# A change to a kernel

A Trainium2 kernel in raw Bass. Each change is traced through the code before it is run; then its result is given, and at the end why.

## The reference

~~~python
import numpy as np
import jax
import jax.numpy as jnp
def _softmax(x, axis=-1):
    return jax.nn.softmax(x, axis=axis)
def _gelu(x):
    return jax.nn.gelu(x, approximate=True)
def _silu(x):
    return jax.nn.silu(x)
def _sigmoid(x):
    return jax.nn.sigmoid(x)
def _layernorm(x, axis=-1, eps=1e-05):
    m = jnp.mean(x, axis=axis, keepdims=True)
    v = jnp.var(x, axis=axis, keepdims=True)
    return (x - m) / jnp.sqrt(v + eps)
def _scatter_add(tgt, idx, src, axis=0):
    return tgt.at[idx].add(src)
def _segment_sum(src, seg, n):
    return jax.ops.segment_sum(src, seg, n)
kernel_name = 'mk_adj_preln_d1_adj_r2_481446'
def setup_inputs(seed: int=0):
    np.random.seed(seed)
    _w = jnp.asarray
    def _rec_inputs():
        import jax
        import jax.numpy as jnp
        _gk = jax.random.key(seed)
        x = 7.22e-05 + 1 * jax.random.normal(jax.random.fold_in(_gk, 1), (64, 128, 1024), jnp.float32)
        _a = jax.random.bernoulli(jax.random.fold_in(_gk, 2), 0.125, (128, 128))
        _a = jnp.logical_or(_a, jnp.swapaxes(_a, -1, -2))
        _a = jnp.logical_or(_a, jnp.eye(128, dtype=bool))
        _af = _a.astype(jnp.float32)
        _af = _af * jax.random.uniform(jax.random.fold_in(_gk, 3), (128, 128), jnp.float32, 0.05, 0.27663)
        adj = _af
        return (x, adj)
    x, adj = _rec_inputs()
    def _L0_gnn_setup():
        import jax, jax.numpy as jnp
        import numpy as np
        N, B, T = (1024, 16, 128)
        key = jax.random.key(seed)
        k1, k2, k3, k4 = jax.random.split(key, 4)
        x = jax.random.normal(k1, (B, T, N), dtype=jnp.float32)
        weight = jax.random.normal(k2, (T, T), dtype=jnp.float32) * (1.0 / np.sqrt(T))
        bias = jax.random.normal(k3, (T,), dtype=jnp.float32) * 0.01
        u = jax.random.uniform(k4, (N * N, 2), dtype=jnp.float32, minval=1e-06, maxval=1.0 - 1e-06)
        gumbel = -jnp.log(-jnp.log(u))
        return {'x': x, 'weight': weight, 'bias': bias, 'gumbel': gumbel}
    _L0_gnn_all = _L0_gnn_setup()
    _L0_gnn_in = {k: v for k, v in _L0_gnn_all.items() if k in ('bias', 'gumbel')}
    del _L0_gnn_all
    return {'x': x, 'adj': adj, 'L0_gnn_bias': _L0_gnn_in['bias'], 'L0_gnn_gumbel': _L0_gnn_in['gumbel']}
def reference(x, adj, L0_gnn_bias, L0_gnn_gumbel):
    import jax
    import jax.numpy as jnp
    def _L0_gnn_ref(x, weight, bias, gumbel):
        import jax, jax.numpy as jnp
        import numpy as np
        N, B, T = (1024, 16, 128)
        xp = jnp.transpose(x, (2, 0, 1))
        n = xp.shape[0]
        xs = jax.lax.stop_gradient(xp)
        x_avg = xs.mean(axis=1)
        x_norm = x_avg / jnp.maximum(jnp.linalg.norm(x_avg, axis=-1, keepdims=True), 1e-12)
        sim = (x_norm @ x_norm.T + 1.0) * 0.5
        sim_flat = sim.reshape(-1)
        score0 = sim_flat + gumbel[:, 0]
        score1 = 1.0 - sim_flat + gumbel[:, 1]
        adj = (score0 > score1).astype(xp.dtype).reshape(n, n)
        adj_sym = jnp.clip(adj + adj.T, 0.0, 1.0)
        nmask = jnp.clip(adj_sym + jnp.eye(n, dtype=xp.dtype), 0.0, 1.0)
        common = nmask @ nmask.T
        max_common = common.max()
        valid = adj_sym * (common > 1.0).astype(xp.dtype) > 0
        struct = jnp.where(valid, common / max_common * common, 0.0)
        W = adj * struct
        deg = W.sum(axis=0)
        dinv = jnp.where(deg > 0, deg ** (-0.5), 0.0)
        Wn = dinv[:, None] * W * dinv[None, :]
        xw = jnp.einsum('nbt,to->nbo', xp, weight)
        out = jnp.einsum('sd,sbt->dbt', Wn, xw) + bias
        return jnp.transpose(out, (1, 2, 0))
    h = jnp.maximum(_layernorm(x, axis=-1), 0.0)
    x = x + _L0_gnn_ref(h, adj, L0_gnn_bias, L0_gnn_gumbel)
    return x
_drawn_inputs = setup_inputs
def setup_inputs(seed=0):
    import zlib
    import numpy as np
    out = dict(_drawn_inputs(seed))
    spreads = {}
    factors = {'L0_gnn_bias': 8.0, 'L0_gnn_gumbel': 3.781}
    for name, (base, spread) in spreads.items():
        noise = np.random.default_rng([zlib.crc32(name.encode()), seed]).standard_normal(out[name].shape)
        drawn = base * np.exp(spread * noise) if base else spread * noise
        out[name] = jnp.asarray(drawn.astype(out[name].dtype))
    for name, factor in factors.items():
        out[name] = (out[name] * factor).astype(out[name].dtype)
    return out
~~~

## The kernel

This version passes the check below. Parts that the changes do not touch are left out, as marked.

~~~python
from contextlib import ExitStack
import concourse.bass as bass
from concourse import mybir
ALU = mybir.AluOpType
ACT = mybir.ActivationFunctionType
F32 = mybir.dt.float32
F32R = mybir.dt.float32r
BF16 = mybir.dt.bfloat16
F16 = mybir.dt.float16
I32 = mybir.dt.int32
AX_X = mybir.AxisListType.X
RMAX = bass.bass_isa.ReduceOp.max
ds = bass.ds
EPS = 1e-5
NORM_MIN = 1e-12
DEG_MIN = 1e-6
H_SCALE = 1024.0
# ... lines 18 to 23 stand in the diff
    S = N // P
    H = N // 2
    G = 4
    RING = 4
# ... lines 28 to 33 stand in the diff
    gumbel_rows = gumbel.rearrange("(c p n) k -> p c n k", p=P, n=N)
    bias_col = bias.rearrange("(t a) -> t a", a=1)
    with ExitStack() as ctx:
        top = [16512]
        def place(offset, name, shape, dtype):
            return nc.alloc_sbuf_tensor_at(name, shape, dtype, offset=offset)
        def region(size):
            start = top[0]
            top[0] += size
            return start
        def keep(name, shape, dtype=F32):
            size = 1
            for s in shape[1:]:
                size *= s
            return place(region(-(-size * (2 if dtype in (BF16, F16) else 4) // 32) * 32), name, shape, dtype)
        def sem(name):
            return ctx.enter_context(nc.semaphore(name))
        ROW = 4 * N
# ... lines 52 to 58 stand in the diff
        w_lo = keep("w_lo", [P, P], F16)
        w_max = keep("w_max", [P, 1])
        w_pow = keep("w_pow", [P, 1])
        w_pow_inv = keep("w_pow_inv", [P, 1])
        unscale = keep("unscale", [P, 1])
        bias_sb = keep("bias_sb", [P, 1])
# ... lines 65 to 77 left out
        norms = keep("norms", [P, B // G, 2, G])
# ... lines 79 to 84 left out
        inv_norm = keep("inv_norm", [P, S])
        degree = keep("degree", [P, S])
# ... lines 87 to 89 left out
        dinv_out = keep("dinv_out", [P, S])
        self_common = keep("self_common", [P, S])
# ... lines 92 to 131 stand in the diff
        w_hi_ready = sem("w_hi_ready")
        w_lo_ready = sem("w_lo_ready")
# ... lines 134 to 139 left out
        noise_pool = sem("noise_pool")
        noise_dve = sem("noise_dve")
# ... lines 142 to 159 left out
        row_done = sem("row_done")
        wide_ready = sem("wide_ready")
# ... lines 162 to 165 left out
        adj_t_ready = sem("adj_t_ready")
# ... lines 167 to 169 left out
        self_ready = sem("self_ready")
        square_all = sem("square_all")
# ... lines 172 to 180 stand in the diff
        x2_in = [sem(f"x2_in{k}") for k in range(XB)]
        h_ready = sem("h_ready")
        h_hi_ready = sem("h_hi_ready")
# ... lines 184 to 194 stand in the diff
                return pairs[:, c]
            return x1[:, (c - 2) // 2, c % 2 * 2:c % 2 * 2 + 2].rearrange("p q n -> p (q n)").rearrange(
                "p (n k) -> p n k", k=2)
# ... lines 198 to 203 stand in the diff
        @block.sync
        def _(sp):
            def load_pair(start, k, pair):
                sp.dma_start(x1[:, k, 2 * pair:2 * pair + 2], x_btn[:, ds(start, 2), :]).then_inc(x1_in[k][pair], 16)
# ... lines 208 to 213 left out
            with sp.Fori(1, STEPS) as j:
                for k in range(RING):
                    g = (j - 1) * RING + k
                    for pair in range(2):
                        sp.wait_ge(pair_summed[pair], g + 1)
                        if pair == 0:
                            sp.wait_ge(share_summed, g + 1)
                        load_pair((g + RING) * G + 2 * pair, k, pair)
            for c in range(S):
                if c >= 2:
                    done = B // G - RING + (c - 2) // 2 + 1
                    sp.wait_ge(pair_summed[c % 2], done)
# ... lines 226 to 245 stand in the diff
            pool.memset(ones[:], 1.0).then_inc(consts_ready, 1)
            pool.memset(zeros[:], 0.0).then_inc(consts_ready, 1)
            pool.wait_ge(consts_zero, 1)
            pool.affine_select(out=ident[:], in_=ident[:], compare_op=ALU.not_equal, fill=1.0, base=0,
# ... lines 250 to 257 left out
            with pool.Fori(0, STEPS) as j:
                for k in range(RING):
# ... lines 260 to 272 left out
                    pool.tensor_tensor(newton_c[:], c_three[:], newton_b[:], ALU.subtract).then_inc(newton_step, 1)
                    pool.wait_ge(newton_step, 6 * g + 5)
                    pool.tensor_tensor(scale, newton_c[:], inv0[:], ALU.mult).then_inc(newton_step, 1)
                    pool.wait_ge(newton_step, 6 * g + 6)
                    pool.tensor_tensor(shift, neg_mean[:], scale, ALU.mult).then_inc(affine_ready, 1)
                    pool.wait_ge(h1_ready, g * G + 1)
# ... lines 279 to 315 stand in the diff
            act.copy(w_hi[:], ps[:, Y, 0:P]).then_inc(w_hi_ready, 1)
            def stdev_of(g):
                act.wait_ge(var_eps_ready, g + 1)
                act.activation(stdev[:], var_eps[:], ACT.Sqrt).then_inc(stdev_ready, 1)
            def h1(g, k, q):
                act.activation(x1[:, k, q], x1[:, k, q], ACT.Relu, scale=affine[:, k % 2, 0, q:q + 1],
                               bias=affine[:, k % 2, 1, q:q + 1]).then_inc(h1_ready, 1)
# ... lines 323 to 333 left out
            for k in range(RING):
                h1_group(STEPS - 1, k, last=(k == RING - 1))
            act.wait_ge(sum_done, 1)
            act.activation(avg_sq[:], ps[:, SUM], ACT.Square, scale=1.0 / (B * H_SCALE)).then_inc(avg_sq_ready, 1)
# ... lines 338 to 363 stand in the diff
            for s in range(S):
                act.wait_ge(self_ready, s + 1)
                if s >= 2:
# ... lines 367 to 393 stand in the diff
                dve.reciprocal(inv, root).then_inc(sem_, 1)
                dve.wait_ge(sem_, n0 + 1)
                dve.tensor_tensor(tmp[0], inv, inv, ALU.mult).then_inc(sem_, 1)
                dve.wait_ge(sem_, n0 + 2)
                dve.tensor_tensor(tmp[1], tmp[0], v, ALU.mult).then_inc(sem_, 1)
# ... lines 399 to 449 left out
            make_noise(dve, 1, noise_dve)
            make_noise(dve, 3, noise_dve)
            dve.wait_ge(sumsq_done, 1)
            dve.tensor_scalar(col_v[:], ps[:, COLS, 0:S], NORM_MIN ** 2, None, ALU.max).then_inc(col_v_ready, 1)
# ... lines 454 to 460 stand in the diff
            dve.wait_ge(avg_ready, 1)
            dve.tensor_tensor(feats[:], avg[:], ps[:, ROWS], ALU.mult).then_inc(feats_ready, 1)
            for s in range(S):
                dve.wait_ge((noise_pool, noise_dve)[s % 2], s // 2 + 1)
                dve.wait_ge(sim_done, s + 1)
                dve.tensor_tensor(adj[:, s], ps[:, s % 2], noise[:, s], ALU.is_gt).then_inc(adj_ready, 1)
            for s in range(S):
                node = slice(s * P, s * P + P)
# ... lines 469 to 476 left out
            def drop_single(s):
                node = slice(s * P, s * P + P)
                dve.wait_ge(square_all, s + 1)
                dve.scalar_tensor_tensor(out=square[:, s % 2, node], in0=square[:, s % 2, node], scalar=1.0,
                                         in1=square[:, s % 2, node], op0=ALU.is_gt,
                                         op1=ALU.mult).then_inc(square_ready, 1)
# ... lines 483 to 500 stand in the diff
            dve.wait_ge(col_step, 6)
            dve.reciprocal(inv_max[:], max_common[:]).then_inc(col_step, 1)
            dve.wait_ge(col_step, 7)
            dve.wait_ge(degree_ready, S)
            dve.tensor_scalar(degree_n[:], degree[:], inv_max[:, 0:1], None, ALU.mult).then_inc(col_step, 1)
# ... lines 506 to 509 left out
            refine(col_v[:], col_sqrt[:], col_inv[:], cols, inv_norm[:], col_step, 9)
# ... lines 511 to 553 stand in the diff
                pe.transpose(ps[:, Y, 0:P], src, ident[:]).then_inc(w_turned, 1)
            pe.wait_ge(consts_ready, 4)
            for half in range(2):
# ... lines 557 to 561 left out
            with pe.Fori(0, STEPS) as j:
                for k in range(RING):
                    g = j * RING + k
                    for q in range(1, G):
                        pe.wait_ge(h1_ready, g * G + q + 1)
                        for half in range(2):
                            mm = pe.matmul(ps[:, SUM, half * H:half * H + H], ident[:],
# ... lines 569 to 572 left out
            for half in range(2):
                mm = pe.matmul(ps[:, SUM, half * H:half * H + H], ident[:], share[:, half * H:half * H + H],
                               start=False, stop=True)
            mm.then_inc(sum_done, 1)
            pe.wait_ge(avg_sq_ready, 1)
# ... lines 578 to 589 stand in the diff
                    pe.wait_ge(adj_ready, s - 1)
                for half in range(2):
                    mm = pe.matmul(ps[:, s % 2, half * H:half * H + H], feats[:, s * P:s * P + P],
                                   feats[:, half * H:half * H + H], start=True, stop=True)
                mm.then_inc(sim_done, 1)
            def transpose_edges(s):
                if s >= 2:
                    pe.wait_ge(adj_t_ready, s - 1)
                for d in range(S):
                    mm = pe.matmul(ps[:, 2 + s % 2, d * P:d * P + P], adj[:, d, s * P:s * P + P], ident_bf[:],
                                   start=True, stop=True)
                mm.then_inc(sym_done, 1)
            def common_step(s, c):
                for half in range(2):
                    mm = pe.matmul(ps[:, s % 2, half * H:half * H + H], nmask[:, c, s * P:s * P + P],
# ... lines 605 to 610 left out
            for c in range(S):
                pe.wait_ge(nmask_ready, c + 1)
                common_step(0, c)
# ... lines 614 to 674 stand in the diff
    import numpy as _np
# ... lines 676 to 691 left out
~~~

## The check

Each version is built for the chip and then run in the instruction-level simulator with its race detector on. The run must end, and the outputs must be finite and agree with the reference within bounds. A version can fail by a data race, a semaphore race, a deadlock, NaN or inf, wrong values, a read of memory that it has not written, or a refusal by the build. The simulator fills memory that was never written with NaN and refuses most reads of bytes that still belong to an earlier tile.

## Change 1, to the kernel above

~~~diff
--- before.py
+++ after.py
@@ -18,6 +18,13 @@
 W_TOP = 2.0 ** 14
 W_MIN = 1e-30
 EXPONENT = 0x7F800000
+B11, B21, B22, T3, T2, T1, T4 = range(7)
+P1, P6, P2, P5, P7, P3, P4 = range(7)
+RIGHT = (B11, T2, B21, T1, T3, B22, T4)
+BANKS = 4
+A11, A12, A21, A22, S1, S2 = range(6)
+LEFT = (A11, S2, A12, S1, A21, A12, A22)
+NUM = 7
 def gnn_program(nc, x, weight, bias, gumbel, out):
     B, T, N = x.shape
     P = 128
@@ -28,6 +35,10 @@
     STEPS = B // G // RING
     CHUNKS_STEP = S // STEPS
     XB = 4
+    PAIRS = B // 2
+    KS = S // 2
+    LAST = KS - 1
+    assert S % 2 == 0 and B >= 4 * XB
     assert T == P and B % (G * RING) == 0 and S % STEPS == 0 and CHUNKS_STEP == 2 and B % XB == 0
     x_btn = x.rearrange("b t n -> t b n")
     out_btn = out.rearrange("b t n -> t b n")
@@ -52,7 +63,6 @@
         ident = keep("ident", [P, P])
         ident_bf = keep("ident_bf", [P, P], BF16)
         ones = keep("ones", [P, P])
-        zeros = keep("zeros", [P, H])
         w_in = keep("w_in", [P, P])
         w_cols = keep("w_cols", [P, P])
         w_hi = keep("w_hi", [P, P], F16)
@@ -92,40 +102,49 @@
         all_common = keep("all_common", [P, S])
         max_common = keep("max_common", [P, 1])
         inv_max = keep("inv_max", [P, 1])
-        a = region(RING * G * ROW)
-        x1 = place(a, "x1", [P, RING, G, N], F32)
-        W_hi = place(a, "W_hi", [P, S, N], F32R)
-        W_lo = place(a + S * ROW, "W_lo", [P, S, N], F32R)
-        b_ = region(S * ROW)
-        noise = place(b_, "noise", [P, S, N], F32)
-        y = place(b_, "y", [P, N], F32)
-        y_hi = place(b_ + ROW, "y_hi", [P, 2, N], F32R)
-        y_lo = place(b_ + 3 * ROW, "y_lo", [P, 2, N], F32R)
-        scaled = place(b_ + 5 * ROW, "scaled", [P, 2, N], F32)
-        adj_t = place(b_ + 4 * ROW, "adj_t", [P, S, N], BF16)
-        c_ = region(4 * ROW)
-        pairs = place(c_, "pairs", [P, 2, N, 2], F32)
-        square = place(c_, "square", [P, 2, N], F32)
-        weights = place(c_ + 2 * ROW, "weights", [P, 2, N], F32)
-        adj = place(region(S * N * 2), "adj", [P, S, N], BF16)
-        nmask = place(region(S * N * 2), "nmask", [P, S, N], BF16)
-        x2 = place(region(XB * ROW), "x2", [P, XB, N], F32)
-        hs = region(ROW)
-        share = place(hs, "share", [P, N], F32)
-        h = place(hs, "h", [P, N], F32)
-        h_hi = place(region(ROW // 2), "h_hi", [P, N], F16)
-        h_lo = place(region(ROW // 2), "h_lo", [P, N], F16)
-        g_ = region(4 * ROW)
-        avg = place(g_, "avg", [P, N], F32)
-        avg_sq = place(g_ + ROW, "avg_sq", [P, N], F32)
-        feats = place(g_ + 2 * ROW, "feats", [P, N], F32)
-        result = place(g_, "result", [P, 2, N], F32)
-        products = place(g_ + 2 * ROW, "products", [P, N], F32)
-        dinv_row = place(g_ + 2 * ROW, "dinv_row", [P, N], F32)
-        wide = place(g_ + 3 * ROW, "wide", [P, S, P], F32)
+        r = region(28 * ROW)
+        x1 = place(r, "x1", [P, RING, G, N], F32)
+        noise = place(r + 16 * ROW, "noise", [P, S, N], F32)
+        pairs = place(r + 24 * ROW, "pairs", [P, 2, N, 2], F32)
+        right_hi = place(r, "right_hi", [P, KS, NUM, H], F32R)
+        right_lo = place(r + 14 * ROW, "right_lo", [P, KS, NUM, H], F32R)
+        first_low0 = place(r + 21 * ROW // 2, "first_low0", [P, N], F16)
+        first_high1 = place(r + 11 * ROW, "first_high1", [P, N], F16)
+        first_low1 = place(r + 23 * ROW // 2, "first_low1", [P, N], F16)
+        first_h = place(r + 49 * ROW // 2, "first_h", [P, N], F32)
+        first_high0 = place(r + 51 * ROW // 2, "first_high0", [P, N], F16)
+        q = region(22 * ROW)
+        share = place(q, "share", [P, N], F32)
+        adj_t = place(q, "adj_t", [P, S, N], BF16)
+        adj = place(q + 4 * ROW, "adj", [P, S, N], BF16)
+        left = place(q, "left", [P, NUM, 2, H], F32R)
+        wide = [place(q + row * ROW, f"wide{row}", [P, S, P], F32) for row in (11, 6)]
+        zeros = place(q + 8 * ROW, "zeros", [P, H], F32)
+        avg = place(q + 8 * ROW, "avg", [P, N], F32)
+        avg_sq = place(q + 9 * ROW, "avg_sq", [P, N], F32)
+        feats = place(q + 10 * ROW, "feats", [P, N], F32)
+        nmask = place(q + 8 * ROW, "nmask", [P, S, N], BF16)
+        y = place(q + 8 * ROW, "y", [P, 6, H], F32)
+        u = place(q + 11 * ROW, "u", [P, 2, H], F32)
+        square = place(q + 12 * ROW, "square", [P, 2, N], F32)
+        h_hi = place(q + 12 * ROW, "h_hi", [P, 2, N], F16)
+        h_lo = place(q + 13 * ROW, "h_lo", [P, 2, N], F16)
+        products = place(q + 14 * ROW, "products", [P, N], F32)
+        h = place(q + 14 * ROW, "h", [P, N], F32)
+        edges = [place(start, f"edges{k}", [P, 2, 2, H], F32) for k, start in enumerate((r + 12 * ROW, q + 15 * ROW))]
+        sums = [place(start, f"sums{k}", [P, 4, H], F32) for k, start in enumerate((r + 26 * ROW, q + 17 * ROW))]
+        dinv_row = place(q + 16 * ROW, "dinv_row", [P, N], F32)
+        result = place(q + 17 * ROW, "result", [P, 2, N], F32)
+        x2 = [place(q + row * ROW, f"x2_{k}", [P, N], F32) for k, row in enumerate((19, 20, 7, 21))]
         assert top[0] <= nc.sbuf_usable_end
         ps = ctx.enter_context(nc.psum_tensor("ps", [P, 4, N], F32))
         SUM, COLS, ROWS, Y = 0, 1, 2, 3
+        def bank(k):
+            return ps[:, k % BANKS // 2, k % 2 * H:k % 2 * H + H]
+        def y_bank(e):
+            return ps[:, 2 + e]
+        def place_of(s):
+            return s % 2 * KS + s // 2
         consts_ready = sem("consts_ready")
         consts_zero = sem("consts_zero")
         params_in = sem("params_in")
@@ -172,9 +191,9 @@
         square_ready = sem("square_ready")
         degree_ready = sem("degree_ready")
         weights_ready = sem("weights_ready")
-        W_hi_ready = sem("W_hi_ready")
-        W_lo_ready = sem("W_lo_ready")
-        W_lo_last = sem("W_lo_last")
+        sums_ready = sem("sums_ready")
+        right_hi_ready = [sem(f"right_hi_ready{k}") for k in range(2)]
+        right_lo_ready = [sem(f"right_lo_ready{k}") for k in range(2)]
         max_ready = sem("max_ready")
         dinv_ready = sem("dinv_ready")
         dinv_row_ready = sem("dinv_row_ready")
@@ -184,11 +203,17 @@
         h_lo_ready = sem("h_lo_ready")
         y_done = sem("y_done")
         y_ready = sem("y_ready")
-        y_hi_ready = sem("y_hi_ready")
-        y_lo_ready = sem("y_lo_ready")
-        agg_done = sem("agg_done")
+        s_ready = sem("s_ready")
+        left_hi_ready = sem("left_hi_ready")
+        left_lo_ready = sem("left_lo_ready")
+        product_done = sem("product_done")
+        p1_copied = sem("p1_copied")
+        u2_ready = sem("u2_ready")
+        u3_ready = sem("u3_ready")
+        u4_ready = sem("u4_ready")
+        c_ready = sem("c_ready")
         scaled_ready = sem("scaled_ready")
-        result_ready = sem("result_ready")
+        result_ready = [sem(f"result_ready{k}") for k in range(2)]
         result_stored = [sem(f"result_stored{k}") for k in range(2)]
         def gumbel_of(c):
             if c < 2:
@@ -198,6 +223,14 @@
         def make_noise(eng, c, sem_):
             eng.wait_ge(pairs_in[c], 16)
             eng.tensor_tensor(noise[:, c], gumbel_of(c)[:, :, 1], gumbel_of(c)[:, :, 0], ALU.subtract).then_inc(sem_, 1)
+        def right_part(i, part):
+            start, n = ((B11, 1), (B21, 2), (T3, 2), (T1, 2))[part]
+            of = (edges[i % 2][:, 0, 0:1], edges[i % 2][:, 1], sums[i % 2][:, 0:2], sums[i % 2][:, 2:4])[part]
+            return right_hi[:, i, start:start + n], right_lo[:, i, start:start + n], of
+        def right_turn(i, part):
+            return part // 2, 2 * i + part % 2 + 1
+        def rows_of_half(t):
+            return t.rearrange("p (m n) -> p m n", n=H)
         def rows(t):
             return t.rearrange("p (c n) -> p c n", n=P)
         block = ctx.enter_context(nc.Block())
@@ -226,20 +259,24 @@
                     if c % 2 == 0:
                         sp.wait_ge(share_summed, done)
                 sp.dma_start(gumbel_of(c), gumbel_rows[:, c]).then_inc(pairs_in[c], 16)
-            for k in range(XB):
-                sp.dma_start(x2[:, k], x_btn[:, k]).then_inc(x2_in[k], 16)
-            def store(b, parity):
-                sp.wait_ge(result_ready, b + 1)
+            def load(b, slot):
+                sp.dma_start(x2[slot].rearrange("p (b n) -> p b n", b=1), x_btn[:, ds(b, 1), :]).then_inc(x2_in[slot], 16)
+            for k in (0, 1, 3):
+                load(k, k)
+            sp.wait_ge(weights_ready, S)
+            load(2, 2)
+            def store(b, turn, parity):
+                sp.wait_ge(result_ready[parity], turn)
                 sp.dma_start(out_btn[:, ds(b, 1), :], result[:, parity:parity + 1]).then_inc(result_stored[parity], 16)
             with sp.Fori(0, B // XB - 1) as i:
                 b = i * XB
                 for k in range(XB):
-                    store(b + k, k % 2)
-                    sp.dma_start(x2[:, k:k + 1], x_btn[:, ds(b + k + XB, 1), :]).then_inc(x2_in[k], 16)
+                    store(b + k, i * 4 + (k // 2 * 2 + 2), k % 2)
+                    load(b + k + XB, k)
             for k in range(XB):
-                store(B - XB + k, k % 2)
+                store(B - XB + k, B - XB + k // 2 * 2 + 2, k % 2)
             for k in range(2):
-                sp.wait_ge(result_stored[k], 16 * (B // 2 + 1))
+                sp.wait_ge(result_stored[k], 16 * (B // 2))
         @block.gpsimd
         def _(pool):
             pool.memset(ident[:], 0.0).then_inc(consts_zero, 1)
@@ -279,37 +316,53 @@
                     pool.tensor_tensor(share[:], share[:], x1[:, k, 0], ALU.add).then_inc(share_summed, 1)
             for c in range(0, S, 2):
                 make_noise(pool, c, noise_pool)
-            def low_h(b):
+            def low_first(b):
                 pool.wait_ge(h_hi_ready, b + 1)
-                if not (isinstance(b, int) and b == 0):
-                    pool.wait_ge(y_done, b)
-                pool.tensor_tensor(h_lo[:], h[:], h_hi[:], ALU.subtract).then_inc(h_lo_ready, 1)
-            def low_y(b, parity):
-                pool.wait_ge(y_hi_ready, b + 1)
-                if not (isinstance(b, int) and b < 2):
-                    pool.wait_ge(agg_done, b - 1)
-                pool.tensor_tensor(y_lo[:, parity], y[:], y_hi[:, parity].bitcast(F32),
-                                   ALU.subtract).then_inc(y_lo_ready, 1)
-            low_h(0)
+                low, high = ((first_low0, first_high0), (first_low1, first_high1))[b]
+                pool.wait_ge(noise_dve, KS)
+                pool.tensor_tensor(low[:], first_h[:], high[:], ALU.subtract).then_inc(h_lo_ready, 1)
+            low_first(0)
+            low_first(1)
+            def low_right(i, part):
+                high, low, of = right_part(i, part)
+                kind, turn = right_turn(i, part)
+                pool.wait_ge(right_hi_ready[kind], turn)
+                pool.tensor_tensor(low, of, high.bitcast(F32), ALU.subtract).then_inc(right_lo_ready[kind], 1)
+            def low_left(p, k):
+                pool.wait_ge(left_hi_ready, p * NUM + k + 1)
+                pool.tensor_tensor(left[:, k, 1], y[:, LEFT[k]], left[:, k, 0].bitcast(F32),
+                                   ALU.subtract).then_inc(left_lo_ready, 1)
+            def low_h(b, parity):
+                pool.wait_ge(h_hi_ready, b + 1)
+                pool.tensor_tensor(h_lo[:, parity], h[:], h_hi[:, parity], ALU.subtract).then_inc(h_lo_ready, 1)
             for s in range(S - 1):
-                if s == 3:
-                    low_h(1)
+                low_right(s // 2, s % 2)
                 if s == S - 2:
                     pool.wait_ge(self_ready, S)
                     pool.partition_all_reduce(all_common[:], self_common[:], P, RMAX).then_inc(max_ready, 1)
-                    low_y(0, 0)
-                pool.wait_ge(W_hi_ready, s + 1)
-                pool.tensor_tensor(W_lo[:, s], weights[:, s % 2], W_hi[:, s].bitcast(F32),
-                                   ALU.subtract).then_inc(W_lo_ready, 1)
-            for b in range(1, 3):
-                low_h(b + 1)
-                low_y(b, b % 2)
-            with pool.Fori(0, B // XB - 1) as i:
-                b = i * XB + 3
-                for k in range(XB):
-                    low_h(b + k + 1)
-                    low_y(b + k, (3 + k) % 2)
-            low_y(B - 1, (B - 1) % 2)
+                if s >= 2 and s % 2 == 0:
+                    low_right(s // 2 - 1, 2)
+                    low_right(s // 2 - 1, 3)
+            low_left(0, P1)
+            low_right(LAST, 1)
+            pool.wait_ge(right_lo_ready[1], 2 * LAST)
+            low_right(LAST, 2)
+            for k in (P6, P2, P5):
+                low_left(0, k)
+            low_right(LAST, 3)
+            def low_pair(p, more=True):
+                for k in (P7, P3, P4):
+                    low_left(p, k)
+                if more:
+                    low_h(p * 2 + 2, 0)
+                    low_h(p * 2 + 3, 1)
+                    for k in (P1, P6, P2, P5):
+                        low_left(p + 1, k)
+            low_pair(0)
+            with pool.Fori(0, (PAIRS - 2) // 2) as i:
+                for k in range(2):
+                    low_pair(i * 2 + (k + 1))
+            low_pair(PAIRS - 1, more=False)
         @block.scalar
         def _(act):
             act.wait_ge(w_turned, 2)
@@ -338,26 +391,43 @@
             act.activation(avg[:], ps[:, SUM], ACT.Copy, scale=1.0 / (B * H_SCALE)).then_inc(avg_ready, 1)
             act.wait_ge(col_v_ready, 1)
             act.activation(col_sqrt[:], col_v[:], ACT.Sqrt).then_inc(col_sqrt_ready, 1)
+            def relu_h(h_, slot, turn):
+                scale, shift = (norms[:, ds(turn, 1), n, slot:slot + 1] for n in range(2))
+                act.activation(h_[:], x2[slot][:], ACT.Relu, scale=scale, bias=shift).then_inc(h_ready, 1)
+            def high_first(b):
+                act.wait_ge(x2_in[b], 16)
+                if b == 1:
+                    act.wait_ge(h_lo_ready, 1)
+                act.wait_ge(noise_pool, 1)
+                relu_h(first_h, b, 0)
+                act.wait_ge(h_ready, b + 1)
+                act.wait_ge(noise_dve, KS)
+                act.copy((first_high0, first_high1)[b][:], first_h[:]).then_inc(h_hi_ready, 1)
             def high_h(b, slot, turn):
                 act.wait_ge(x2_in[slot], 16 * (turn + 1))
-                if not (isinstance(b, int) and b == 0):
-                    act.wait_ge(h_lo_ready, b)
-                scale, shift = (norms[:, ds(turn, 1), n, slot:slot + 1] for n in range(2))
-                act.activation(h[:], x2[:, slot], ACT.Relu, scale=scale, bias=shift).then_inc(h_ready, 1)
+                act.wait_ge(h_lo_ready, b)
+                relu_h(h, slot, turn)
                 act.wait_ge(h_ready, b + 1)
-                if not (isinstance(b, int) and b == 0):
-                    act.wait_ge(y_done, b)
-                act.copy(h_hi[:], h[:]).then_inc(h_hi_ready, 1)
-            def high_W(s):
-                act.wait_ge(weights_ready, s + 1)
-                act.copy(W_hi[:, s], weights[:, s % 2]).then_inc(W_hi_ready, 1)
-            def high_y(b, parity):
-                act.wait_ge(y_ready, b + 1)
-                if not (isinstance(b, int) and b < 2):
-                    act.wait_ge(agg_done, b - 1)
-                act.copy(y_hi[:, parity], y[:]).then_inc(y_hi_ready, 1)
+                act.wait_ge(y_done, b - 1)
+                act.copy(h_hi[:, slot % 2], h[:]).then_inc(h_hi_ready, 1)
+            def high_right(i, part):
+                high, low, of = right_part(i, part)
+                if part < 2:
+                    act.wait_ge(weights_ready, 2 * i + part + 1)
+                else:
+                    act.wait_ge(sums_ready, 4 * i + 2 * part - 2)
+                act.copy(high, of).then_inc(right_hi_ready[right_turn(i, part)[0]], 1)
+            def high_left(p, k, first=False):
+                if k in (P1, P4):
+                    act.wait_ge(y_ready, p * 2 + (1 if k == P1 else 2))
+                elif k in (P6, P7, P3):
+                    act.wait_ge(s_ready, p * 4 + {P6: 2, P7: 3, P3: 4}[k])
+                if not first:
+                    act.wait_ge(product_done, (p - 1) * NUM + k + 1)
+                act.copy(left[:, k, 0], y[:, LEFT[k]]).then_inc(left_hi_ready, 1)
             act.wait_ge(norms_ready, B // G)
-            high_h(0, 0, 0)
+            high_first(0)
+            high_first(1)
             for s in range(S):
                 act.wait_ge(sym_done, s + 1)
                 act.copy(adj_t[:, s], ps[:, 2 + s % 2]).then_inc(adj_t_ready, 1)
@@ -367,27 +437,46 @@
                     act.wait_ge(weights_ready, s - 1)
                     act.wait_ge(degree_ready, s - 1)
                 act.activation(square[:, s % 2], ps[:, s % 2], ACT.Square).then_inc(square_all, 1)
-                if 0 < s < S - 1:
-                    high_W(s - 1)
-                if s == 3:
-                    high_h(1, 1, 0)
+                if s == S - 1:
+                    act.wait_ge(y_done, 2)
+                if s:
+                    high_right((s - 1) // 2, (s - 1) % 2)
+                if s >= 3 and s % 2:
+                    high_right((s - 3) // 2, 2)
+                    high_right((s - 3) // 2, 3)
             act.wait_ge(col_v_ready, 2)
             act.activation(col_sqrt[:], col_v[:], ACT.Sqrt).then_inc(col_sqrt_ready, 1)
-            high_y(0, 0)
-            high_W(S - 2)
-            high_W(S - 1)
-            high_h(2, 2, 0)
-            high_y(1, 1)
-            act.wait_ge(row_done, 2)
-            act.copy(dinv_row[:], ps[:, ROWS]).then_inc(dinv_row_ready, 1)
-            high_h(3, 3, 0)
-            high_y(2, 0)
-            with act.Fori(1, B // XB) as i:
-                for k in range(XB):
-                    b = i * XB + k
-                    high_h(b, k, i)
-                    high_y(b - 1, (k + 1) % 2)
-            high_y(B - 1, (B - 1) % 2)
+            high_left(0, P1, first=True)
+            high_right(LAST, 1)
+            act.wait_ge(right_lo_ready[0], 2 * LAST)
+            high_right(LAST, 2)
+            high_left(0, P6, first=True)
+            high_left(0, P2, first=True)
+            high_left(0, P5, first=True)
+            high_right(LAST, 3)
+            def high_pair(p, turn, slot, first=False, more=True):
+                high_left(p, P7, first)
+                act.wait_ge(product_done, p * NUM + P1 + 1)
+                if not first:
+                    act.wait_ge(c_ready, p * 4 - 1)
+                act.copy(u[:, 0], bank(P1)).then_inc(p1_copied, 1)
+                high_left(p, P3, first)
+                if first:
+                    act.wait_ge(row_done, 2)
+                    act.wait_ge(sums_ready, 4 * KS)
+                    act.wait_ge(right_lo_ready[0], 2 * KS)
+                    act.copy(dinv_row[:], ps[:, ROWS]).then_inc(dinv_row_ready, 1)
+                high_left(p, P4, first)
+                if more:
+                    for e in range(2):
+                        high_h(p * 2 + (2 + e), slot + e, turn)
+                    for k in (P1, P6, P2, P5):
+                        high_left(p + 1, k)
+            high_pair(0, 0, 2, first=True)
+            with act.Fori(1, PAIRS // 2) as i:
+                for k in range(2):
+                    high_pair(i * 2 + (k - 1), i, 2 * k)
+            high_pair(PAIRS - 1, 0, 0, more=False)
         @block.vector
         def _(dve):
             def refine(v, root, inv, tmp, out_, sem_, n0):
@@ -454,7 +543,7 @@
             dve.wait_ge(col_sqrt_ready, 1)
             cols = (col_a[:], col_b[:], col_c[:])
             refine(col_v[:], col_sqrt[:], col_inv[:], cols, inv_norm[:], col_step, 0)
-            dve.tensor_copy(wide[:], inv_norm[:].unsqueeze(2).to_broadcast([P, S, P])).then_inc(wide_ready, 1)
+            dve.tensor_copy(wide[0][:], inv_norm[:].unsqueeze(2).to_broadcast([P, S, P])).then_inc(wide_ready, 1)
             make_noise(dve, 5, noise_dve)
             make_noise(dve, 7, noise_dve)
             dve.wait_ge(row_done, 1)
@@ -483,18 +572,35 @@
             def sum_degree(s):
                 dve.wait_ge(square_ready, s + 1)
                 dve.tensor_tensor_reduce(products[:], square[:, s % 2], adj_t[:, s], 1.0, 0.0, ALU.mult, ALU.add,
-                                         degree[:, s:s + 1]).then_inc(degree_ready, 1)
+                                         degree[:, place_of(s):place_of(s) + 1]).then_inc(degree_ready, 1)
             def weigh(s):
-                if s >= 2:
-                    dve.wait_ge(W_lo_ready, s - 1)
-                dve.tensor_tensor(weights[:, s % 2], square[:, s % 2], adj[:, s], ALU.mult).then_inc(weights_ready, 1)
+                if s >= 4:
+                    dve.wait_ge(right_lo_ready[0], s // 2 * 2 - 2)
+                dve.tensor_tensor(edges[s // 2 % 2][:, s % 2], rows_of_half(square[:, s % 2]), rows_of_half(adj[:, s]),
+                                  ALU.mult).then_inc(weights_ready, 1)
+            def sum_blocks(i, part):
+                (b11, b12), (b21, b22) = ((edges[i % 2][:, n, m] for m in range(2)) for n in range(2))
+                t3, t2, t1, t4 = (sums[i % 2][:, n] for n in range(4))
+                if part == 0:
+                    dve.wait_ge(weights_ready, 2 * i + 2)
+                    if i >= 2:
+                        dve.wait_ge(right_lo_ready[1], 2 * i - 2)
+                    dve.tensor_tensor(t3, b22, b12, ALU.subtract).then_inc(sums_ready, 1)
+                    dve.wait_ge(sums_ready, 4 * i + 1)
+                    dve.tensor_tensor(t2, t3, b11, ALU.add).then_inc(sums_ready, 1)
+                else:
+                    dve.tensor_tensor(t1, b12, b11, ALU.subtract).then_inc(sums_ready, 1)
+                    dve.wait_ge(sums_ready, 4 * i + 2)
+                    dve.tensor_tensor(t4, b21, t2, ALU.subtract).then_inc(sums_ready, 1)
             for s in range(S):
                 self_count(s)
                 if s:
                     sum_degree(s - 1)
-                if 0 < s < S - 1:
                     weigh(s - 1)
                 drop_single(s)
+                if s and s % 2 == 0:
+                    sum_blocks(s // 2 - 1, 0)
+                    sum_blocks(s // 2 - 1, 1)
             sum_degree(S - 1)
             dve.wait_ge(max_ready, 1)
             dve.tensor_reduce(max_common[:], all_common[:], AX_X, ALU.max).then_inc(col_step, 1)
@@ -511,43 +617,101 @@
             dve.tensor_tensor(dinv[:], inv_norm[:], has_edge[:], ALU.mult).then_inc(dinv_ready, 1)
             dve.wait_ge(dinv_ready, 1)
             dinv_rows = dinv[:].unsqueeze(2).to_broadcast([P, S, P])
-            def scale_y(b):
+            def scale_y(b, e, splits):
                 dve.wait_ge(y_done, b + 1)
-                if not (isinstance(b, int) and b == 0):
-                    dve.wait_ge(y_hi_ready, b)
-                    dve.wait_ge(y_lo_ready, b)
-                dve.tensor_tensor(rows(y[:]), rows(ps[:, Y]), dinv_rows, ALU.mult).then_inc(y_ready, 1)
-            def finish(b, parity, slot, stored):
-                dve.wait_ge(agg_done, b + 1)
-                dve.scalar_tensor_tensor(out=scaled[:, parity], in0=ps[:, parity], scalar=unscale[:, 0:1],
-                                         in1=dinv_row[:], op0=ALU.mult, op1=ALU.mult).then_inc(scaled_ready, 1)
-                dve.wait_ge(scaled_ready, b + 1)
-                dve.wait_ge(result_stored[parity], stored)
-                dve.scalar_tensor_tensor(out=result[:, parity], in0=scaled[:, parity], scalar=bias_sb[:, 0:1],
-                                         in1=x2[:, slot], op0=ALU.add, op1=ALU.add).then_inc(result_ready, 1)
-            dve.nop().then_inc(result_stored[0], 16)
-            dve.nop().then_inc(result_stored[1], 16)
-            scale_y(0)
+                if splits is not None:
+                    dve.wait_ge(left_lo_ready, splits)
+                dve.tensor_tensor(y[:, 2 * e:2 * e + 2].rearrange("p e (c n) -> p (e c) n", n=P), rows(y_bank(e)),
+                                  dinv_rows, ALU.mult).then_inc(y_ready, 1)
+            def sum_rows(p, n):
+                if n == 1:
+                    dve.wait_ge(y_ready, p * 2 + 2)
+                    dve.tensor_tensor(y[:, S1], y[:, A21], y[:, A22], ALU.add).then_inc(s_ready, 1)
+                elif n == 2:
+                    dve.wait_ge(s_ready, p * 4 + 1)
+                    dve.tensor_tensor(y[:, S2], y[:, S1], y[:, A11], ALU.subtract).then_inc(s_ready, 1)
+                elif n == 3:
+                    dve.wait_ge(s_ready, p * 4 + 2)
+                    dve.tensor_tensor(y[:, A21], y[:, A11], y[:, A21], ALU.subtract).then_inc(s_ready, 1)
+                else:
+                    dve.wait_ge(s_ready, p * 4 + 3)
+                    dve.wait_ge(left_lo_ready, p * NUM + P2 + 1)
+                    dve.tensor_tensor(y[:, A12], y[:, A12], y[:, S2], ALU.subtract).then_inc(s_ready, 1)
+            def add_u2(p):
+                dve.wait_ge(p1_copied, p + 1)
+                dve.wait_ge(product_done, p * NUM + P6 + 1)
+                dve.tensor_tensor(u[:, 1], u[:, 0], bank(P6), ALU.add).then_inc(u2_ready, 1)
+            def add_u4(p):
+                dve.wait_ge(u2_ready, p + 1)
+                dve.wait_ge(product_done, p * NUM + P5 + 1)
+                dve.tensor_tensor(u[:, 0], u[:, 1], bank(P5), ALU.add).then_inc(u4_ready, 1)
+            def add_u3(p):
+                dve.tensor_tensor(u[:, 1], u[:, 1], bank(P7), ALU.add).then_inc(u3_ready, 1)
+            def half(e, m):
+                return result[:, e, m * H:m * H + H]
+            def add_bias_x(e, m, slot):
+                dve.scalar_tensor_tensor(out=half(e, m), in0=half(e, m), scalar=bias_sb[:, 0:1],
+                                         in1=x2[slot][:, m * H:m * H + H], op0=ALU.add,
+                                         op1=ALU.add).then_inc(result_ready[e], 1)
+            def add_c(p, n, k, e, m, addend):
+                dve.wait_ge(product_done, p * NUM + k + 1)
+                dve.tensor_tensor(half(e, m), addend, bank(k), ALU.add).then_inc(c_ready, 1)
+            def finish_c(p, n, e, m, slot):
+                dve.wait_ge(c_ready, p * 4 + n)
+                dve.scalar_tensor_tensor(out=half(e, m), in0=half(e, m), scalar=unscale[:, 0:1],
+                                         in1=dinv_row[:, m * H:m * H + H], op0=ALU.mult,
+                                         op1=ALU.mult).then_inc(scaled_ready, 1)
+                dve.wait_ge(scaled_ready, p * 4 + n)
+                add_bias_x(e, m, slot)
+            scale_y(0, 0, None)
             dve.tensor_scalar(dinv_out[:], dinv[:], inv_max[:, 0:1], None, ALU.mult).then_inc(dinv_ready, 1)
-            weigh(S - 2)
             weigh(S - 1)
+            scale_y(1, 1, None)
+            sum_blocks(LAST, 0)
+            sum_rows(0, 1)
+            sum_rows(0, 2)
+            sum_blocks(LAST, 1)
             dve.wait_ge(dinv_ready, 2)
-            dve.tensor_copy(wide[:], dinv_out[:].unsqueeze(2).to_broadcast([P, S, P])).then_inc(wide_ready, 1)
-            dve.wait_ge(W_hi_ready, S)
-            dve.tensor_tensor(W_lo[:, S - 1], weights[:, (S - 1) % 2], W_hi[:, S - 1].bitcast(F32),
-                              ALU.subtract).then_inc(W_lo_last, 1)
-            scale_y(1)
-            dve.wait_ge(dinv_row_ready, 1)
-            for b in range(3):
-                if b:
-                    scale_y(b + 1)
-                finish(b, b % 2, b, 16 * (b // 2 + 1))
-            with dve.Fori(1, B // XB) as i:
-                for k in range(XB):
-                    b = i * XB + k
-                    scale_y(b)
-                    finish(b - 1, (k + 1) % 2, (k - 1) % XB, 16 * (i * 2 + (k - 1) // 2 + 1))
-            finish(B - 1, (B - 1) % 2, XB - 1, 16 * ((B - 1) // 2 + 1))
+            dve.tensor_copy(wide[1][:], dinv_out[:].unsqueeze(2).to_broadcast([P, S, P])).then_inc(wide_ready, 1)
+            sum_rows(0, 3)
+            sum_rows(0, 4)
+            def pair(p, slot, first=False, more=True):
+                add_u2(p)
+                if first:
+                    dve.wait_ge(right_lo_ready[1], 2 * KS)
+                else:
+                    dve.wait_ge(result_stored[0], p * 16)
+                add_c(p, 1, P2, 0, 0, u[:, 0])
+                if first:
+                    dve.wait_ge(dinv_row_ready, 1)
+                finish_c(p, 1, 0, 0, slot)
+                add_u4(p)
+                if more:
+                    scale_y(p * 2 + 2, 0, p * NUM + NUM - 1)
+                if not first:
+                    dve.wait_ge(result_stored[1], p * 16)
+                dve.wait_ge(u4_ready, p + 1)
+                add_c(p, 2, P7, 1, 1, u[:, 0])
+                add_u3(p)
+                if more:
+                    scale_y(p * 2 + 3, 1, p * NUM + NUM)
+                    sum_rows(p + 1, 1)
+                    sum_rows(p + 1, 2)
+                finish_c(p, 2, 1, 1, slot + 1)
+                add_c(p, 3, P3, 0, 1, u[:, 0])
+                finish_c(p, 3, 0, 1, slot)
+                if more:
+                    sum_rows(p + 1, 3)
+                dve.wait_ge(u3_ready, p + 1)
+                add_c(p, 4, P4, 1, 0, u[:, 1])
+                finish_c(p, 4, 1, 0, slot + 1)
+                if more:
+                    sum_rows(p + 1, 4)
+            pair(0, 0, first=True)
+            with dve.Fori(0, (PAIRS - 2) // 2) as i:
+                for k in range(2):
+                    pair(i * 2 + (k + 1), (2 * k + 2) % XB)
+            pair(PAIRS - 1, 2, more=False)
         @block.tensor
         def _(pe):
             def turn(src):
@@ -578,12 +742,12 @@
             for s in range(S):
                 mm = pe.matmul(ps[:, COLS, s:s + 1], avg_sq[:, s * P:s * P + P], ones[:, 0:1], start=True, stop=True)
             mm.then_inc(sumsq_done, 1)
-            def spread(n):
-                pe.wait_ge(wide_ready, n)
+            def spread(n, order):
+                pe.wait_ge(wide_ready, n + 1)
                 for s in range(S):
-                    mm = pe.matmul(ps[:, ROWS, s * P:s * P + P], wide[:, s], ident[:], start=True, stop=True)
+                    mm = pe.matmul(ps[:, ROWS, s * P:s * P + P], wide[n][:, order(s)], ident[:], start=True, stop=True)
                 mm.then_inc(row_done, 1)
-            spread(1)
+            spread(0, lambda s: s)
             pe.wait_ge(feats_ready, 1)
             for s in range(S):
                 if s >= 2:
@@ -614,61 +778,76 @@
                 common_step(1, c)
                 if c + 2 < S:
                     transpose_edges(c + 2)
-            def project(b):
-                pe.wait_ge(h_hi_ready, b + 1)
-                pe.wait_ge(h_lo_ready, b + 1)
-                if not (isinstance(b, int) and b == 0):
-                    pe.wait_ge(y_ready, b)
-                for s in range(S):
-                    node = slice(s * P, s * P + P)
-                    pe.matmul(ps[:, Y, node], h_hi[:, node], w_hi[:], start=True, stop=False)
-                    pe.matmul(ps[:, Y, node], h_hi[:, node], w_lo[:], start=False, stop=False)
-                    mm = pe.matmul(ps[:, Y, node], h_lo[:, node], w_hi[:], start=False, stop=True)
-                mm.then_inc(y_done, 1)
-            def aggregate_high(b, parity, first=False):
-                pe.wait_ge(y_hi_ready, b + 1)
-                if not (isinstance(b, int) and b < 2):
-                    pe.wait_ge(scaled_ready, b - 1)
-                for s in range(S):
-                    for W_part in (W_hi, W_lo):
-                        if first:
-                            if W_part is W_hi:
-                                pe.wait_ge(W_hi_ready, s + 1)
-                            elif s < S - 1:
-                                pe.wait_ge(W_lo_ready, s + 1)
-                            else:
-                                pe.wait_ge(W_lo_last, 1)
-                        for half in range(2):
-                            pe.matmul(ps[:, parity, half * H:half * H + H], y_hi[:, parity, s * P:s * P + P],
-                                      W_part[:, s, half * H:half * H + H],
-                                      start=(s == 0 and W_part is W_hi), stop=False)
-            def aggregate_low(b, parity):
-                pe.wait_ge(y_lo_ready, b + 1)
-                for s in range(S):
-                    for half in range(2):
-                        mm = pe.matmul(ps[:, parity, half * H:half * H + H], y_lo[:, parity, s * P:s * P + P],
-                                       W_hi[:, s, half * H:half * H + H], start=False, stop=(s == S - 1))
-                mm.then_inc(agg_done, 1)
-            pe.wait_ge(w_lo_ready, 1)
-            pe.wait_ge(adj_t_ready, S)
-            project(0)
             for s in range(2, S):
                 pe.wait_ge(square_all, s - 1)
                 for c in range(S):
                     common_step(s, c)
+            def project(b, e, high, low):
+                pe.wait_ge(h_hi_ready, b + 1)
+                pe.wait_ge(h_lo_ready, b + 1)
+                for s in range(S):
+                    node = slice(s * P, s * P + P)
+                    out_ = y_bank(e)[:, place_of(s) * P:place_of(s) * P + P]
+                    pe.matmul(out_, high[:, node], w_hi[:], start=True, stop=False)
+                    pe.matmul(out_, high[:, node], w_lo[:], start=False, stop=False)
+                    mm = pe.matmul(out_, low[:, node], w_hi[:], start=False, stop=True)
+                mm.then_inc(y_done, 1)
+            def product(p, k, first=False):
+                right = RIGHT[k]
+                part = (0, 1, 1, 2, 2, 3, 3)[right]
+                kind = part // 2
+                pe.wait_ge(left_hi_ready, p * NUM + k + 1)
+                for i in range(KS):
+                    for right_ready, half_ in ((right_hi_ready, right_hi), (right_lo_ready, right_lo)):
+                        if first:
+                            pe.wait_ge(right_ready[kind], right_turn(i, part)[1])
+                        pe.matmul(bank(k), left[:, k, 0, i * P:i * P + P], half_[:, i, right],
+                                  start=(i == 0 and half_ is right_hi), stop=False)
+                pe.wait_ge(left_lo_ready, p * NUM + k + 1)
+                for i in range(KS):
+                    mm = pe.matmul(bank(k), left[:, k, 1, i * P:i * P + P], right_hi[:, i, right],
+                                   start=False, stop=(i == KS - 1))
+                mm.then_inc(product_done, 1)
+            def pair(p, first=False, more=True):
+                if not first:
+                    pe.wait_ge(u3_ready, p)
+                product(p, P1, first)
+                if not first:
+                    pe.wait_ge(c_ready, p * 4 - 1)
+                product(p, P6, first)
+                if not first:
+                    pe.wait_ge(c_ready, p * 4)
+                product(p, P2, first)
+                if first:
+                    spread(1, place_of)
+                else:
+                    pe.wait_ge(u4_ready, p)
+                product(p, P5, first)
+                pe.wait_ge(p1_copied, p + 1)
+                product(p, P7, first)
+                if more:
+                    if first:
+                        pe.wait_ge(dinv_row_ready, 1)
+                    else:
+                        pe.wait_ge(y_ready, p * 2 + 2)
+                    project(p * 2 + 2, 0, h_hi[:, 0], h_lo[:, 0])
+                pe.wait_ge(u2_ready, p + 1)
+                product(p, P3, first)
+                if more:
+                    project(p * 2 + 3, 1, h_hi[:, 1], h_lo[:, 1])
+                pe.wait_ge(c_ready, p * 4 + 1)
+                product(p, P4, first)
+            pe.wait_ge(w_lo_ready, 1)
+            pe.wait_ge(adj_t_ready, S)
+            project(0, 0, first_high0, first_low0)
+            project(1, 1, first_high1, first_low1)
             pe.wait_ge(square_all, S)
-            aggregate_high(0, 0, first=True)
-            project(1)
-            aggregate_low(0, 0)
-            spread(2)
-            with pe.Fori(0, (B - 2) // 2) as i:
-                b = i * 2 + 1
+            pe.wait_ge(self_ready, S)
+            pair(0, first=True)
+            with pe.Fori(0, (PAIRS - 2) // 2) as i:
                 for k in range(2):
-                    project(b + k + 1)
-                    aggregate_high(b + k, (1 + k) % 2)
-                    aggregate_low(b + k, (1 + k) % 2)
-            aggregate_high(B - 1, (B - 1) % 2)
-            aggregate_low(B - 1, (B - 1) % 2)
+                    pair(i * 2 + (k + 1))
+            pair(PAIRS - 1, more=False)
 _INS = ['x', 'adj', 'L0_gnn_bias', 'L0_gnn_gumbel']
 _OUTS = [((64, 128, 1024), 'float32')]
 def kernel(**inputs):
~~~

### Trace

1. Hunks in order.
   - Constants: Winograd block indices, and the product order P1,P6,P2,P5,P7,P3,P4 = 0..6.
   - `PAIRS`=32, KS=4, LAST=3.
   - `zeros` moves out of the keeps. All large buffers are re-laid into `r` (28 rows of 4096 B) and `q` (22 rows).
   - PSUM: `bank(k)` uses banks 0-3, `y_bank(e)` uses ps[:,2] and ps[:,3].
   - Semaphores: `right_hi_ready`/`right_lo_ready` pairs, `left_*`, `product_done`, `u*`, `c_ready`, `result_ready[2]`.
   - SP: loads of x2 slots, and stores by turn.
   - Pool: low halves of h, right and left.
   - ACT: high halves and the copy of P1.
   - DVE: `weigh` into `edges`, `sum_blocks`, `sum_rows`, and the combination of products.
   - PE: `spread(n, order)`, projections of two batches, seven products per pair.

2. Algebra. S1=A21+A22, S2=S1-A11, A21 becomes A11-A21, A12 becomes A12-S2. t3=B22-B12, t2=t3+B11, t1=B12-B11, t4=B21-t2. The last has the opposite sign to Winograd's T4, so does C21 = U3+P4 hold? Yes, because P4 = A22·t4 is negated. C11=P1+P2, u4=P1+P6+P5, C22=u4+P7, C12=u4+P3, U3=P1+P6+P7: all correct. `RIGHT` and `(0,1,1,2,2,3,3)[right]` agree with `right_part`.

3. Node order. Rows s even are block 1 and s odd block 2. `place_of(s)` = s%2*4+s//2 is used for the degree column, the y_bank column and `wide[n][:, order(s)]`. `spread(0, lambda s: s)` serves natural-order norms. Contraction block i of A11 is s=2i, which matches `edges[i%2][:, 0]`.

4. Space. The two regions take 204800 B; from 16512 they end at 221312 without the keeps. The printed square keeps take 2816 B, five columns 160, norms 512. Other keeps are in left-out lines, so the total cannot be formed. If the limit is the 224 KiB of active partition, 229376, about 4.5 KB remain for them.

5. First h and the gumbel overlay. `first_h` r24.5-25.5 and `first_high0` r25.5-26 lie in `pairs` c=0, and `act.wait_ge(noise_pool, 1)` covers its reader. `first_low0`, `first_high1`, `first_low1` at r10.5-12 lie in gumbel chunk 7 (x1 rows 10-12). ACT and Pool both wait `noise_dve` ≥ 4, which includes c=7. `first_h` is reused for b=1 after `h_lo_ready` ≥ 1.

6. Right blocks over old data. right_hi i occupies 3.5 rows from 3.5i; right_lo i starts at 14+3.5i. For i=3, right_hi B11,B21,B22 overwrite r10.5-12, so are the projections finished? At s=7 ACT runs `act.wait_ge(y_done, 2)`. T3..T4 overwrite `edges0`, r12-14: `right_lo_ready[0]` ≥ 6 and sums_ready ≥ 14 end all its readers. right_lo T3..T4 overwrite `sums0`, r26-28: Pool waits `right_lo_ready[1]` ≥ 6, and the high copies preceded those. right_lo B11..B22 cover `first_h` and `first_high0`, behind right_hi 7, thus behind y_done 2.

7. Double buffers. `weigh(6)` needs right_lo[0] ≥ 4, the low halves of i=1; `sum_blocks(3,0)` needs right_lo[1] ≥ 4. Pool issues (1,2),(1,3) at s=4 after (2,0); ACT issues (2,0),(1,2),(1,3) at s=5. Could this cycle? (2,0) needs weigh(4) in DVE trip 5, which needs only right_lo[0] ≥ 2. ACT trip 7 issues its square before waiting y_done 2, and PE's projections follow the common steps up to s=7, which need square_all 6. No cycle appears.

8. q overlays.
   - `zeros` and `avg` share q8; the printed zero matmuls precede sum_done.
   - `nmask` q8-12 covers avg, avg_sq, feats and wide0. The DVE loop that follows has waited sim_done ≥ 8.
   - `y` q8-11 covers nmask: `scale_y` waits y_done ≥ 1, and PE issues `project(0)` after every common step. The Trainium skill says matmuls complete in program order.
   - `left` q0-7 covers adj_t and adj. P1 waits y_ready 1, which follows degree_ready S; the adj rows under P7 and P3 were read by weigh(0..3).
   - wide1 q6-7 shares left k=6; P4's copy comes after `act.wait_ge(row_done, 2)`.
   - x2_2 at q7 holds adj 6,7; SP waits weights_ready ≥ 8.
   - dinv_row q16 lies in edges1: sums_ready ≥ 16 and right_lo[0] ≥ 8 guard it.
   - result q17-19 lies on sums1: DVE waits right_lo[1] ≥ 8.

9. PSUM banks. Banks are P1:0, P6:1, P2:2, P5:3, P7:0, P3:1, P4:2. P7 waits p1_copied, P3 waits u2_ready, P4 waits c_ready 4p+1. In the next pair P1 waits u3_ready p, P6 c_ready 4p-1, P2 c_ready 4p, P5 u4_ready p. Each is the last reader of its bank. The first P1 waits square_all 8 and self_ready 8. `spread(1)` writes ps[:,2]: wide_ready 2 follows DVE's wait for y_ready 2, and project(2) waits dinv_row_ready. Later projections wait y_ready 2p+2, covering both y banks. Each product restarts accumulation once, alone in its bank, as the Trainium skill requires for first_mm.

10. y reuse, p=0, 1 and middle. `scale_y(2p+2,0,7p+6)` overwrites A11,A12; the sixth low part is P3, the last use of A12. `scale_y(2p+3,1,7p+7)` waits for all seven. A12 changes after left_lo 7p+3 (P2 split). left[:,k,0] is rewritten after product_done 7(p-1)+k+1. u0 is rewritten after c_ready 4p-1, C12's read. All are sufficient.

11. h and x2. `high_h(b)` waits h_lo_ready b and y_done b-1, freeing h and h_hi[slot%2]. ACT's loop: i=1,k=0 gives p=1, b=4,5, slots 0,1; i=15,k=1 gives p=30, b=62,63. DVE slots: p=1 slot 2, p=2 slot 0, p=31 slot 2.

12. Stores. Each pair adds two to each result_ready[e]; batch 2p+e needs 2p+2. i=0,k=2 waits 4; the tail k=0 waits 62, k=3 waits 64. The rewrite waits result_stored ≥ 16p, and the end waits 512, 32 stores per parity. Loading slot k follows its store's wait, so x2 has been read.

13. Steady-state deadlock check. DVE in pair p stops at y_done 2p+3; PE reaches that after P7, whose left part needs S3, made in pair p-1. ACT's high_h(2p+2) needs the batch stored in pair p-1. PE's project(2p+3) follows P3, which needs S4, made at the end of pair p-1. ACT then takes P1 of p+1 once y_ready 2p+3 arrives. Progress continues. At p=0, `low_right(3,3)` follows three left lows on Pool; ACT emits in the same order.

14. Legality. DVE product sums take one PSUM input each; Pool touches SBUF only; each product fills 512 fp32, one bank. Each counter has one incrementing engine.

15. No fault was found. The riskiest access is right_hi[3] over the first-h buffers and edges0, closed by `act.wait_ge(y_done, 2)` and `act.wait_ge(right_lo_ready[0], 2 * LAST)`. The residual risk is the unseen keeps against the space limit. The forecast is a pass.

Verdict before the run: it passes the check (chance of passing: 83 in 100).

### Result

The version gave wrong values.

~~~text
output 0 (64, 128, 1024): relative error 2.641e-02 (under 2e-2 is asked for); farthest at (41, 11, 1005): 2.6621861457824707 for 3.0713741779327393
~~~

## Trying a fix

Output 0 is finite but misses its bound: relative error 2.641e-02, with 2.6621861457824707 for 3.0713741779327393 at (41, 11, 1005). The added line `(b11, b12), (b21, b22) = ((edges[i % 2][:, n, m] for m in range(2)) for n in range(2))` sets it off. Python's outer unpacking first collects both inner generators, running `n` to 1; each inner one looks up `n` only when unpacked afterwards. Thus `b11` is `b21` and `b12` is `b22`: `t3` and `t4` become 0, `t2` becomes B21, `t1` becomes B22-B21. C11 survives; the other three blocks are wrong, C22, which holds the reported element, among them. The repair must bind each block with its own `n`; one flat generator does. The generator in `relu_h` is flat and sound.

~~~diff
--- before.py
+++ after.py
@@ -580,5 +580,5 @@
                                   ALU.mult).then_inc(weights_ready, 1)
             def sum_blocks(i, part):
-                (b11, b12), (b21, b22) = ((edges[i % 2][:, n, m] for m in range(2)) for n in range(2))
+                b11, b12, b21, b22 = (edges[i % 2][:, n, m] for n in range(2) for m in range(2))
                 t3, t2, t1, t4 = (sums[i % 2][:, n] for n in range(4))
                 if part == 0:
~~~

The flat generator yields blocks (0,0), (0,1), (1,0), (1,1) at the right moment, so `t3`, `t2`, `t1` and `t4` match the combination of products. Space and counts stay. The sums now read row 0 of `edges`: `weights_ready` covers its writes, the `weigh` that overwrites it comes after `sum_degree`'s wait for `square_ready`, raised by a `drop_single` that DVE issues after those sums, and the overlay of `right_hi` waits for `sums_ready` 14. What remains is rounding in sums that were zero before, or a second hidden fault; a pass is expected. Chance of passing: 91 in 100.

The patched version passed the check.

The run confirms that binding each view with its own `n` was the whole repair that the check needed; the patched version was not run on a chip. The patch cures the fault: the instructions now read the intended blocks, with no wait added, and it gives up no overlap and no part of the change. No other printed line nests generators this way. The run gave no error figure, so the margin to 2e-2 stays unknown.

## Why change 1 failed

The rule is Python's, applied to the printed code: a generator's element expression is evaluated when it is consumed, with the current value of the enclosing variable. Before the change there were no block sums and no nested generator: `weigh` multiplied whole rows. A chip would be harmed too, since the wrong operands are in the built instructions; not run there.

The trace in hindsight. Step 2 went wrong. It took t3, t2 and t1 from the `tensor_tensor` lines and concluded "all correct", assuming without checking that `b11` and `b12` are the blocks their names say. The line that binds them was never evaluated; step 7 handled `sum_blocks` only for its waits. Executing that printed line in the order in which Python unpacks it gives `edges[i % 2][:, 1, 0]` for `b11`.

Step 4 also undercounted the printed keeps: `inv_norm`, `degree`, `dinv_out`, `self_common`, `all_common`, `max_common` and `inv_max` add seven times 32, or 224 bytes. Against its assumed 229376 that leaves 4352 bytes, not about 4.5 KB. Step 8 called the zero matmuls printed, but the only printed use of `zeros` is its memset; any matmul that reads it stands in left-out lines. Step 15 named space as the residual risk, while the risk was in operand selection; the patched version passed with the layout unchanged.

To carry over. When a change builds operand views through nested generators, evaluate the binding line as Python does before checking the arithmetic on its names: the element expression of an inner generator unpacked after its outer one is exhausted sees only the last outer index.
